# Weight loads split over pipeline trips, added early TensorE matmuls on a zero tile, and an earlier spectrum product on VectorE at the first full trip

A Trainium2 kernel in raw Bass, reviewed for correctness before it was run.

## The reference

~~~python
import numpy as np
import jax
import jax.numpy as jnp
def _softmax(x, axis=-1):
    return jax.nn.softmax(x, axis=axis)
def _gelu(x):
    return jax.nn.gelu(x, approximate=True)
def _silu(x):
    return jax.nn.silu(x)
def _sigmoid(x):
    return jax.nn.sigmoid(x)
def _layernorm(x, axis=-1, eps=1e-05):
    m = jnp.mean(x, axis=axis, keepdims=True)
    v = jnp.var(x, axis=axis, keepdims=True)
    return (x - m) / jnp.sqrt(v + eps)
def _scatter_add(tgt, idx, src, axis=0):
    return tgt.at[idx].add(src)
def _segment_sum(src, seg, n):
    return jax.ops.segment_sum(src, seg, n)
kernel_name = 'mk_xattn_ffn_d1_seqx_r8_fab4b9'
def setup_inputs(seed: int=0):
    np.random.seed(seed)
    _w = jnp.asarray
    def _rec_inputs():
        import jax
        import jax.numpy as jnp
        _rk = jax.random.key(seed)
        x = -0.000125 + 0.9999 * jax.random.normal(jax.random.fold_in(_rk, 1), (32, 64, 512), jnp.float32)
        _lenS = 64 - jax.random.randint(jax.random.fold_in(_rk, 7), (32,), 0, max(1, 64 // 4) + 1, jnp.int32)
        _lenS2 = 64 - jax.random.randint(jax.random.fold_in(_rk, 8), (32,), 0, max(1, 64 // 4) + 1, jnp.int32)
        _ctx_4096P = jax.random.normal(jax.random.fold_in(_rk, 11), (32, 16, 512), jnp.float32)
        _ctx_4096c = jax.random.dirichlet(jax.random.fold_in(_rk, 511), 0.3 * jnp.ones((16,), jnp.float32), (32, 64))
        _ctx_4096t = jnp.einsum('bsk,bkd->bsd', _ctx_4096c, _ctx_4096P)
        _ctx_4096t = _ctx_4096t * jax.lax.rsqrt(jnp.mean(jnp.square(_ctx_4096t)) + 1e-12) * 0.953939
        ctx_4096 = -1.52775e-05 + 0.999936 * (_ctx_4096t + 0.3 * jax.random.normal(jax.random.fold_in(_rk, 611), (32, 64, 512), jnp.float32))
        return (x, ctx_4096)
    x, ctx_4096 = _rec_inputs()
    def _L0_xattn_setup():
        import jax, jax.numpy as jnp
        import numpy as np
        H = 8
        C = 2
        def _autocorrelation(Q, K, V):
            B, L, D = Q.shape
            d = D // H
            q = Q.reshape(B, L, H, d).transpose(0, 2, 1, 3)
            k = K.reshape(B, L, H, d).transpose(0, 2, 1, 3)
            v = V.reshape(B, L, H, d).transpose(0, 2, 1, 3)
            qf = jnp.fft.fft(q, axis=2)
            kf = jnp.fft.fft(k, axis=2)
            corr = jnp.fft.ifft(qf * jnp.conj(kf), axis=2).real
            topk = int(C * np.log(L))
            w, idx = jax.lax.top_k(corr.transpose(0, 1, 3, 2), topk)
            w = jax.nn.softmax(w, axis=-1)
            pos = jnp.arange(L)[:, None]
            out = jnp.zeros_like(v)
            for i in range(topk):
                g = jnp.minimum(idx[:, :, None, :, i] + pos, L - 1)
                out = out + w[:, :, None, :, i] * jnp.take_along_axis(v, g, axis=2)
            return out.transpose(0, 2, 1, 3).reshape(B, L, D)
        key = jax.random.key(seed)
        k1, k2, k3 = jax.random.split(key, 3)
        B, L, D = (16, 64, 512)
        Q = jax.random.normal(k1, (B, L, D), dtype=jnp.float32)
        K = jax.random.normal(k2, (B, L, D), dtype=jnp.float32)
        V = jax.random.normal(k3, (B, L, D), dtype=jnp.float32)
        return {'Q': Q, 'K': K, 'V': V}
    _L0_xattn_all = _L0_xattn_setup()
    _L0_xattn_in = {k: v for k, v in _L0_xattn_all.items() if k in ()}
    del _L0_xattn_all
    def _L0_ffn_setup():
        import jax, jax.numpy as jnp
        import numpy as np
        HIDDEN = 512
        MOE_INTER = 128
        SHARED_INTER = 512
        NUM_EXPERTS = 16
        TOP_K = 2
        def _moe_forward(x, gate_w, w_gate_up, w_down, shared_w_gate_up, shared_w_down):
            orig_shape = x.shape
            x2 = x.reshape(-1, orig_shape[-1])
            gu_s = x2 @ shared_w_gate_up.T
            g_s, u_s = jnp.split(gu_s, 2, axis=-1)
            shared_out = jax.nn.silu(g_s) * u_s @ shared_w_down.T
            logits = x2 @ gate_w.T
            probs = jax.nn.softmax(logits, axis=-1)
            topk_vals, topk_idx = jax.lax.top_k(probs, TOP_K)
            topk_vals = topk_vals / jnp.sum(topk_vals, axis=-1, keepdims=True)
            combine = jnp.sum(jax.nn.one_hot(topk_idx, NUM_EXPERTS, dtype=x2.dtype) * topk_vals[..., None], axis=1)
            gu = jnp.einsum('th,eih->eti', x2, w_gate_up)
            g, u = jnp.split(gu, 2, axis=-1)
            act = jax.nn.silu(g) * u
            out_e = jnp.einsum('eti,ehi->eth', act, w_down)
            moe_out = jnp.einsum('eth,te->th', out_e, combine)
            return (moe_out + shared_out).reshape(orig_shape)
        key = jax.random.key(seed)
        ks = jax.random.split(key, 6)
        s = 0.02
        hidden_states = jax.random.normal(ks[0], (2, 256, HIDDEN), dtype=jnp.float32)
        gate_w = jax.random.normal(ks[1], (NUM_EXPERTS, HIDDEN), dtype=jnp.float32) * s
        w_gate_up = jax.random.normal(ks[2], (NUM_EXPERTS, 2 * MOE_INTER, HIDDEN), dtype=jnp.float32) * s
        w_down = jax.random.normal(ks[3], (NUM_EXPERTS, HIDDEN, MOE_INTER), dtype=jnp.float32) * s
        shared_w_gate_up = jax.random.normal(ks[4], (2 * SHARED_INTER, HIDDEN), dtype=jnp.float32) * s
        shared_w_down = jax.random.normal(ks[5], (HIDDEN, SHARED_INTER), dtype=jnp.float32) * s
        return {'hidden_states': hidden_states, 'gate_w': gate_w, 'w_gate_up': w_gate_up, 'w_down': w_down, 'shared_w_gate_up': shared_w_gate_up, 'shared_w_down': shared_w_down}
    _L0_ffn_all = _L0_ffn_setup()
    _L0_ffn_in = {k: v for k, v in _L0_ffn_all.items() if k in ('gate_w', 'w_gate_up', 'w_down', 'shared_w_gate_up', 'shared_w_down')}
    del _L0_ffn_all
    return {'x': x, 'ctx_4096': ctx_4096, 'L0_ffn_gate_w': _L0_ffn_in['gate_w'], 'L0_ffn_w_gate_up': _L0_ffn_in['w_gate_up'], 'L0_ffn_w_down': _L0_ffn_in['w_down'], 'L0_ffn_shared_w_gate_up': _L0_ffn_in['shared_w_gate_up'], 'L0_ffn_shared_w_down': _L0_ffn_in['shared_w_down']}
def reference(x, ctx_4096, L0_ffn_gate_w, L0_ffn_w_gate_up, L0_ffn_w_down, L0_ffn_shared_w_gate_up, L0_ffn_shared_w_down):
    import jax
    import jax.numpy as jnp
    def _L0_xattn_ref(Q, K, V):
        import jax, jax.numpy as jnp
        import numpy as np
        H = 8
        C = 2
        def _autocorrelation(Q, K, V):
            B, L, D = Q.shape
            d = D // H
            q = Q.reshape(B, L, H, d).transpose(0, 2, 1, 3)
            k = K.reshape(B, L, H, d).transpose(0, 2, 1, 3)
            v = V.reshape(B, L, H, d).transpose(0, 2, 1, 3)
            qf = jnp.fft.fft(q, axis=2)
            kf = jnp.fft.fft(k, axis=2)
            corr = jnp.fft.ifft(qf * jnp.conj(kf), axis=2).real
            topk = int(C * np.log(L))
            w, idx = jax.lax.top_k(corr.transpose(0, 1, 3, 2), topk)
            w = jax.nn.softmax(w, axis=-1)
            pos = jnp.arange(L)[:, None]
            out = jnp.zeros_like(v)
            for i in range(topk):
                g = jnp.minimum(idx[:, :, None, :, i] + pos, L - 1)
                out = out + w[:, :, None, :, i] * jnp.take_along_axis(v, g, axis=2)
            return out.transpose(0, 2, 1, 3).reshape(B, L, D)
        return _autocorrelation(Q, K, V)
    def _L0_ffn_ref(hidden_states, gate_w, w_gate_up, w_down, shared_w_gate_up, shared_w_down):
        import jax, jax.numpy as jnp
        import numpy as np
        HIDDEN = 512
        MOE_INTER = 128
        SHARED_INTER = 512
        NUM_EXPERTS = 16
        TOP_K = 2
        def _moe_forward(x, gate_w, w_gate_up, w_down, shared_w_gate_up, shared_w_down):
            orig_shape = x.shape
            x2 = x.reshape(-1, orig_shape[-1])
            gu_s = x2 @ shared_w_gate_up.T
            g_s, u_s = jnp.split(gu_s, 2, axis=-1)
            shared_out = jax.nn.silu(g_s) * u_s @ shared_w_down.T
            logits = x2 @ gate_w.T
            probs = jax.nn.softmax(logits, axis=-1)
            topk_vals, topk_idx = jax.lax.top_k(probs, TOP_K)
            topk_vals = topk_vals / jnp.sum(topk_vals, axis=-1, keepdims=True)
            combine = jnp.sum(jax.nn.one_hot(topk_idx, NUM_EXPERTS, dtype=x2.dtype) * topk_vals[..., None], axis=1)
            gu = jnp.einsum('th,eih->eti', x2, w_gate_up)
            g, u = jnp.split(gu, 2, axis=-1)
            act = jax.nn.silu(g) * u
            out_e = jnp.einsum('eti,ehi->eth', act, w_down)
            moe_out = jnp.einsum('eth,te->th', out_e, combine)
            return (moe_out + shared_out).reshape(orig_shape)
        return _moe_forward(hidden_states, gate_w, w_gate_up, w_down, shared_w_gate_up, shared_w_down)
    x = x + _L0_xattn_ref(_layernorm(x, axis=-1), ctx_4096, ctx_4096)
    x = x + _L0_ffn_ref(_layernorm(x, axis=-1), L0_ffn_gate_w, L0_ffn_w_gate_up, L0_ffn_w_down, L0_ffn_shared_w_gate_up, L0_ffn_shared_w_down)
    return x
_drawn_inputs = setup_inputs
def setup_inputs(seed=0):
    import zlib
    import numpy as np
    out = dict(_drawn_inputs(seed))
    spreads = {}
    factors = {'L0_ffn_gate_w': 4.719,
     'L0_ffn_w_gate_up': 4.378,
     'L0_ffn_w_down': 4.408,
     'L0_ffn_shared_w_gate_up': 2.816,
     'L0_ffn_shared_w_down': 2.808}
    for name, (base, spread) in spreads.items():
        noise = np.random.default_rng([zlib.crc32(name.encode()), seed]).standard_normal(out[name].shape)
        drawn = base * np.exp(spread * noise) if base else spread * noise
        out[name] = jnp.asarray(drawn.astype(out[name].dtype))
    for name, factor in factors.items():
        out[name] = (out[name] * factor).astype(out[name].dtype)
    return out
~~~

## The kernel before

This version passed the check below.

Parts that the change does not touch are left out, as marked.

~~~python
from contextlib import ExitStack
import numpy as np
import concourse.bass as bass
from concourse import mybir
F32 = mybir.dt.float32
F32R = mybir.dt.float32r
I32 = mybir.dt.int32
U32 = mybir.dt.uint32
ALU = mybir.AluOpType
ACT = mybir.ActivationFunctionType
AX = mybir.AxisListType
P = 128
SEQS, L, D = 32, 64, 512
TOKENS = SEQS * L
PAIRS = TOKENS // P
KB = D // P
TOPK = 8
SEGS = 2 * KB
E = 16
INTER = 128
SHARED = 512
SB = SHARED // P
CHOICES = 2
SLOT_TILES = (CHOICES * TOKENS + E * (P - 1)) // P
JW = SLOT_TILES + 1
RING = 4
EXPERT = KB * 2 * INTER + D
DOWN = KB * 2 * INTER
SLOT = 2 * EXPERT
ROWS_LOW, ROWS_HIGH = 4, 8
ROWS = ROWS_LOW + ROWS_HIGH
XG = 6
GROUPS = 4
GT = PAIRS // GROUPS
EPS = 1e-5
EVEN = 96
HALF = 64
TAKEN = -3.0e38
YTILES = 10
YBUFS = YTILES * CHOICES
SPLIT_FIRST = 2
# ... lines 42 to 77 left out
CONSTANTS = [
# ... lines 79 to 84 left out
EARLY = 3 + 4 * P
def constants():
    p = np.arange(P)
    values = {
# ... lines 89 to 92 left out
        "count": np.tile(p, (P, 1)), "tile_edge": np.tile(np.where(np.arange(E) > 0, P * np.arange(E), -1), (P, 1)),
# ... lines 94 to 97 left out
def build(nc, x, ctx, consts, gate, w_experts, sh_gu, sh_down, out):
    with ExitStack() as stack:
        def sb(name, shape, dt=F32):
            return stack.enter_context(nc.sbuf_tensor(name, shape, dt))
        def over(tenants):
            held = ExitStack()
            made = [held.enter_context(nc.sbuf_tensor(n, [P, w], dt)) for n, w, dt in tenants]
# ... lines 105 to 107 left out
        def sem(name):
            sems[name] = stack.enter_context(nc.semaphore(name))
# ... lines 110 to 115 left out
        x2_rows = nc.dram_tensor("x2_rows", [TOKENS, D], F32, kind="Internal").ap()
        x_slots = nc.dram_tensor("x_slots", [SLOT_TILES * P, D], F32, kind="Internal").ap()
        y_rows = nc.dram_tensor("y_rows", [SLOT_TILES * P, D], F32, kind="Internal").ap()
# ... lines 119 to 132 left out
        RAW = KB * 2 * SHARED + SB * D
# ... lines 134 to 148 left out
        xn = silu_sb[:, :]
        ctx_first = [[cut() for _ in range(2)] for _ in range(3)]
        ctx_rest = [cut() for _ in range(3)]
        products_in = [cut(), cut()]
        expz, lagw, lagwT = cut(), cut(), cut()
        out_prod = [cut(), cut()]
# ... lines 155 to 160 left out
        assert SB * P == D and GT == SB
        def tile_of(tensor, p):
            return tensor[:, bass.ds(p * D, D)]
        def act_block(m):
            return sh_act.rearrange("p (t m n) -> p t m n", t=GT, m=SB)[:, :, m]
        raw = [where[:, 0:EXPERT] for where in (x2T, spare)]
        xg = [where[:, EXPERT:EXPERT + D] for where in (x2T, spare)] + [tile_of(x2T, t) for t in range(GT, 2 * GT)]
        assert EXPERT + D <= GT * D and len(xg) == XG
        y_out = [xg_sb[:, i * D:(i + 1) * D] for i in range(2)]
# ... lines 170 to 175 left out
        def row_place(t):
            return t if t < ROWS_LOW else ROWS_LOW + (t - ROWS_LOW) % ROWS_HIGH
        def row_turn(t):
            return 1 if t < ROWS else 2
        def row_buffer(t):
            i = row_place(t)
            return rows_low[:, i * D:(i + 1) * D] if i < ROWS_LOW else shgu_sb[:, (i - ROWS_LOW) * D:(i - ROWS_LOW + 1) * D]
        def slot(e):
            return ring[:, e % RING * SLOT:(e % RING + 1) * SLOT]
        y_in = [x2T[:, i * D:(i + 1) * D] for i in range(2 * GT)]
        y_in += [ring_f32[:, i * D:(i + 1) * D] for i in range(YBUFS - 2 * GT)]
        assert (YBUFS - 2 * GT) * D <= 2 * SLOT
# ... lines 188 to 220 left out
        bank = [stack.enter_context(nc.psum_tensor(f"bank{i}", [P, D], F32)) for i in range(8)]
        ps_rest, ps_in0, ps_in1, ps_corr, ps_T, ps_w0, ps_w1, ps_out = bank
        ps_in, ps_w = (ps_in0, ps_in1), (ps_w0, ps_w1)
        ps_xgT, ps_gu, ps_y, ps_actT = bank[1:3], bank[6:8], bank[3:5], bank[5]
        ps_gate, ps_up, ps_shared = (bank[1], bank[6]), bank[2], (bank[0], bank[5], bank[3], bank[4])
        ps_rank, ps_total = bank[3], bank[4]
        early_loaded, const_loaded = sem("early_loaded"), sem("const_loaded")
        x_loaded, ctx_loaded = [sem("x_loaded0"), sem("x_loaded1")], [sem("ctx_loaded0"), sem("ctx_loaded1")]
        gate_loaded, shgu_loaded, shd_loaded = sem("gate_loaded"), sem("shgu_loaded"), sem("shd_loaded")
        x2_stored = [sem("x2_stored0"), sem("x2_stored1")]
        stats_done = [sem("x_stats_done"), sem("resid_stats_done")]
# ... lines 232 to 236 left out
        ctx_hi_ready, ctx_lo_ready = sem("ctx_hi_ready"), sem("ctx_lo_ready")
        xn_ready, x_spectrum = sem("xn_ready"), sem("x_spectrum")
        ctx_first_psum, ctx_first_ready = sem("ctx_first_psum"), sem("ctx_first_ready")
        ctx_rest_psum, ctx_rest_ready = sem("ctx_rest_psum"), sem("ctx_rest_ready")
        products_ready, corr_psum = sem("products_ready"), sem("corr_psum")
        maxima_ready, top_neg_ready, top_diff_ready = sem("maxima_ready"), sem("top_neg_ready"), sem("top_diff_ready")
        lags_marked, top_exp_ready = sem("lags_marked"), sem("top_exp_ready")
# ... lines 244 to 253 left out
        tables_ready, pos_ready = sem("tables_ready"), sem("pos_ready")
        zeros_ready, slots_zeroed = sem("zeros_ready"), sem("slots_zeroed")
        rows_loaded = [sem(f"rows_loaded{i}") for i in range(ROWS)]
        rows_scattered = [sem(f"rows_scattered{i}") for i in range(ROWS)]
# ... lines 258 to 287 left out
        WEIGHT_BLOCKS = [(i % 2, i // 2) for i in range(2 * SB)]
# ... lines 289 to 301 left out
        def _(sp):
            def load_pair(h, b):
                p = 2 * h + b
                wait(sp, ctx_rest_psum, p - 1)
                wait(sp, stats_done[0], p - 1)
                sp.dma_start(tile_of(resid, p), x[bass.ds(p * P, P), :]).then_inc(x_loaded[b], 16)
                sp.dma_start(ctx_in[b], ctx[bass.ds(p * P, P), :]).then_inc(ctx_loaded[b], 16)
            def iteration(h, b, n):
                if live(n, 2) and n != -2:
                    load_pair(h + 1, b)
                if live(n, -2):
                    p, pb = pair(h, b, -2)
                    sp.wait_ge(x2n_ready, p + 1)
                    sp.dma_start(x2_rows[bass.ds(p * P, P), :], x2n[pb]).then_inc(x2_stored[pb], 16)
                if live(n, 0):
                    for j in range(n * SLOT_TILES // PAIRS, (n + 1) * SLOT_TILES // PAIRS):
                        sp.wait_ge(zeros_ready, 1)
                        sp.dma_start(x_slots[j * P:(j + 1) * P, :], tile_of(x2T, PAIRS - 1)).then_inc(slots_zeroed, 16)
                if n == 2:
                    sp.dma_start(shgu_sb[:, :], sh_gu[:, :]).then_inc(shgu_loaded, 16)
                    sp.dma_start(shd_sb[:, :], sh_down[:, :]).then_inc(shd_loaded, 16)
            sp.dma_start(tile_of(resid, 0), x[0:P, :]).then_inc(x_loaded[0], 16)
            sp.dma_start(const_sb[:, 0:EARLY], consts[:, 0:EARLY]).then_inc(early_loaded, 16)
            sp.dma_start(ctx_in[0], ctx[0:P, :]).then_inc(ctx_loaded[0], 16)
            sp.dma_start(const_sb[:, EARLY:], consts[:, EARLY:]).then_inc(const_loaded, 16)
            sp.dma_start(gate_sb[:, :], gate[:, :]).then_inc(gate_loaded, 16)
            run(iteration)
            for b in range(2):
                sp.wait_ge(x2_stored[b], 16 * PAIRS // 2)
            for t in range(PAIRS):
                if t == ROWS_LOW:
                    sp.wait_ge(sh_up_psum, SB)
                    sp.wait_ge(weights_lo_ready, 2 * SB)
                if t >= ROWS:
                    sp.wait_ge(rows_scattered[row_place(t)], 16 * CHOICES)
                sp.dma_start(row_buffer(t), x2_rows[t * P:(t + 1) * P, :]).then_inc(rows_loaded[row_place(t)], 16)
# ... lines 338 to 350 left out
            with sp.Fori(0, PAIRS) as t:
                sp.wait_ge(y_added, t + 1)
                sp.wait_ge(sh_added, t + 1)
                sp.dma_start(out[bass.ds(t * P, P), :], tile_of(resid, t)).then_inc(out_stored, 16)
            sp.wait_ge(out_stored, 16 * PAIRS)
        @block.tensor
        def _(pe):
            mm = nc.tensor.matmul
            def split_product(ps, a, b, start, stop):
                terms = ((0, 0), (0, 1), (1, 0))
                for n, (i, k) in enumerate(terms):
                    last = mm(ps, a[i], b[k], start=start and n == 0, stop=stop and n == len(terms) - 1)
                return last
            def of_halves(halves, pick):
                return tuple(pick(half) for half in halves)
            def each_sequence(psums, w, data, width):
                for s in range(2):
                    rows = slice(s * HALF, (s + 1) * HALF)
                    last = mm(psums[s][0:width, :], w[rows, 0:width], data[rows, :], start=True, stop=True)
                return last
            def iteration(h, b, n):
                if n == 0:
                    pe.wait_ge(const_loaded, 16)
                    pe.wait_ge(gate_loaded, 16)
                if live(n, 0):
                    pe.wait_ge(products_ready, n + 1)
                    wait(pe, masked, n)
                    for c in range(KB):
                        for s in range(2):
                            at = c * P + s * L
                            last = mm(ps_corr[:, at:at + L], products_in[s][0:EVEN, c * P:(c + 1) * P], C["corr"][0:EVEN, :],
                                      start=True, stop=True)
                    last.then_inc(corr_psum, 1)
                if n == PAIRS:
                    shared_half(0, 0, 0, range(2, KB))
                if live(n, -1):
                    pe.wait_ge(lagw_ready, n)
                    wait(pe, x2T_ready, n - 2)
                    for c in range(KB):
                        cols = slice(c * P, (c + 1) * P)
                        last = nc.tensor.transpose(ps_T[:, cols], lagw[:, cols], C["identity"])
                    last.then_inc(lagwT_psum, 1)
                if n == PAIRS + 1:
                    shared_half(0, 0, 1, range(2, KB))
                    shared_half(0, 1, 0, range(2))
                if n == PAIRS + 2:
                    shared_half(0, 1, 0, range(2, 3))
                if live(n, 1):
                    pe.wait_ge(ctx_lo_ready, n + 2)
                    terms = ((0, 0), (0, 1), (1, 0))
                    for k, (i, j) in enumerate(terms):
                        for s in range(2):
                            rows = slice(s * HALF, (s + 1) * HALF)
                            last = mm(ps_in[s][:, :], matrices_halves[i][rows, 0:P], ctx_halves[j][rows, :],
                                      start=k == 0, stop=k == len(terms) - 1)
                    last.then_inc(ctx_first_psum, 1)
                if n == PAIRS - 1:
                    pe.wait_ge(shgu_loaded, 16)
                    pe.wait_ge(x2T_kept, GT)
                    shared_half(0, 0, 0, range(2))
                if live(n, -1):
                    pe.wait_ge(lagwT_ready, n)
                    wait(pe, out_products_ready, n - 1)
                    each_sequence(ps_w, C["first"], lagwT, P).then_inc(w_first_psum, 1)
                    wait(pe, ctx_rest_ready, min(n + 1, PAIRS))
                    mm(ps_rest[:, :], C["rest"], lagwT, start=True, stop=True).then_inc(w_rest_psum, 1)
                if live(n, -3):
                    pb = (n - 3) % 2
                    pe.wait_ge(x2T_ready, n - 2)
                    wait(pe, resid_ready, min(n - 1, PAIRS))
                    for c in range(KB):
                        last = mm(ps_out[:, 0:E], x2T_tile[pb][:, c * P:(c + 1) * P], gate_sb[:, c * E:(c + 1) * E],
                                  start=c == 0, stop=c == KB - 1)
                    last.then_inc(logits_psum, 1)
                if live(n, 1):
                    pe.wait_ge(xn_ready, n + 2)
                    pe.wait_ge(ctx_first_ready, n + 2)
                    each_sequence(ps_in, C["first"], xn, EVEN).then_inc(x_spectrum, 1)
                    wait(pe, w_rest_ready, n)
                    split_product(ps_rest[:, :], of_halves(matrices_halves, lambda w: w[:, P:2 * P]), ctx_halves,
                                  True, True).then_inc(ctx_rest_psum, 1)
                if n == PAIRS:
                    shared_half(0, 0, 1, range(2))
                if live(n, -1):
# ... lines 435 to 437 left out
                    for s in range(2):
                        mm(ps_out[s * HALF:(s + 1) * HALF, :], C["out_first"], out_prod[s], start=True, stop=False, skip_group_check=True)
                    pe.wait_ge(out_rest_ready, n)
                    mm(ps_out[:, :], C["out_rest"], w_rest, start=False, stop=True, skip_group_check=True).then_inc(out_psum, 1)
                if live(n, -2):
                    pe.wait_ge(x2n_ready, n - 1)
                    wait(pe, lagwT_ready, min(n, PAIRS))
                    for c in range(KB):
                        cols = slice(c * P, (c + 1) * P)
                        last = nc.tensor.transpose(ps_T[:, cols], x2n[n % 2][:, cols], C["identity"])
                    last.then_inc(x2T_psum, 1)
            def shared_tokens(g, c, where=x2T):
                cols = where[:, bass.ds(g * GT * D, GT * D)]
                return cols.rearrange("p (t c n) -> p c t n", t=GT, c=KB)[:, c]
            def shared_half(g, m, part, blocks=range(KB)):
                ps, done, read = ((ps_gate[m % 2], sh_gate_psum, sh_silu), (ps_up, sh_up_psum, sh_act_ready))[part]
                if 0 in blocks:
                    wait(pe, read, g * SB + m + part - 1)
                for c in blocks:
                    col = c * 2 * SHARED + part * SHARED + m * P
                    last = mm(ps[:, :].rearrange("p (t n) -> p t n", t=GT), shgu_sb[:, col:col + P], shared_tokens(g, c),
                              start=c == 0, stop=c == KB - 1)
                if KB - 1 in blocks:
                    last.then_inc(done, 1)
            def shared_down(g, t):
                if t == 0:
                    pe.wait_ge(sh_act_ready, (g + 1) * SB)
                for m in range(SB):
                    last = mm(ps_shared[t][:, :], sh_act[:, (t * SB + m) * P:(t * SB + m + 1) * P],
                              shd_sb[:, m * D:(m + 1) * D], start=m == 0, stop=m == SB - 1)
                last.then_inc(sh_out_psum, 1)
            def split_half(g, m, part):
# ... lines 470 to 497 left out
            def split_down_late(g, t):
                for m in range(SB):
                    split_down_part(g, t, m)
            pe.wait_ge(matrices_lo_ready, 1)
            run(iteration)
            shared_half(0, 1, 0, range(3, KB))
            pe.wait_ge(logits_ready, PAIRS)
            shared_half(0, 1, 1)
            pe.wait_ge(chosen_ready, 1)
            mm(ps_rank[:, 0:PAIRS * E], C["earlier"], chosen_any, start=True, stop=True)
            mm(ps_total[:, 0:PAIRS * E], C["ones"], chosen_any, start=True, stop=True).then_inc(counts_psum, 1)
            shared_half(0, 2, 0)
            shared_half(0, 2, 1)
            shared_half(0, 3, 0)
            shared_half(0, 3, 1)
            pe.wait_ge(shd_loaded, 16)
            shared_down(0, 0)
            shared_down(0, 1)
            pe.wait_ge(pos_ready, 1)
            shared_down(0, 2)
            shared_down(0, 3)
            for i, (part, m) in enumerate(WEIGHT_BLOCKS):
                pe.wait_ge(weights_lo_ready, i + 1)
                split_half(1, m, part)
            def transposes(j):
                pe.wait_ge(xg_loaded[j % XG], 16 * (j // XG + 1))
                wait(pe, xgT_lo_ready, j - 1)
                for c in range(KB):
                    cols = slice(c * P, (c + 1) * P)
                    last = nc.tensor.transpose(ps_xgT[j % 2][:, cols], xg[j % XG][:, cols], C["identity"])
                last.then_inc(xgT_psum, 1)
            def weights_at(j):
# ... lines 530 to 543 left out
            def down(j, at):
                pe.wait_ge(actT_lo_ready, j + 1)
                wait(pe, y_ready, j - 1)
                split_product(ps_y[j % 2][:, :], actT_halves[j % 2], of_expert(at, DOWN, D), True, True).then_inc(expert_tiles, 1)
            pe.wait_ge(down_lo_ready, SB)
            split_down_early(1)
# ... lines 550 to 586 left out
        def _(act):
# ... lines 588 to 596 left out
            def weights_hi(first, last):
                for part, m in WEIGHT_BLOCKS[first:last]:
                    copy(weight_block(shgu_hi, part, m), weight_block(shgu_sb, part, m)).then_inc(weights_hi_ready, 1)
            def iteration(h, b, n):
                if live(n, -3):
# ... lines 602 to 605 left out
                if n == PAIRS + 2:
                    act.wait_ge(x2T_ready, PAIRS)
                    act.wait_ge(slots_zeroed, 16 * SLOT_TILES)
                    copy(tile_of(x2T, PAIRS - 1), x2T_tile[(PAIRS - 1) % 2]).then_inc(x2T_kept, 1)
                if live(n, -1):
                    act.wait_ge(lagwT_psum, n)
                    wait(act, w_rest_psum, n - 1)
                    copy(lagwT, ps_T[:, :]).then_inc(lagwT_ready, 1)
                if live(n, 1):
                    act.wait_ge(ctx_first_psum, n + 2)
                    wait(act, out_products_ready, n - 1)
                    copy(ctx_first[(n + 1) % 3][0], ps_in[0][:, :])
                    copy(ctx_first[(n + 1) % 3][1], ps_in[1][:, :]).then_inc(ctx_first_ready, 1)
                if n == PAIRS + 1:
                    shared_silu(0, 0)
# ... lines 621 to 632 left out
                if live(n, -3):
                    act.wait_ge(logits_psum, n - 2)
                    copy(logits[:, (n - 3) * E:(n - 2) * E], ps_out[:, 0:E]).then_inc(logits_ready, 1)
                if live(n, -2):
                    wait(act, x2T_psum, n - 3)
                    wait(act, x2_stored[n % 2], 16 * ((n - 2) // 2))
                    normalise(1, x2n[n % 2], tile_of(resid, n - 2), n - 2, x2n_ready)
                if live(n, 1):
                    act.wait_ge(ctx_rest_psum, n + 2)
                    wait(act, out_rest_ready, n - 1)
                    copy(ctx_rest[(n + 1) % 3], ps_rest[:, :]).then_inc(ctx_rest_ready, 1)
                if live(n, 2):
                    p = n + 2
                    act.wait_ge(ctx_loaded[p % 2], 16 * (p // 2 + 1))
                    wait(act, ctx_rest_psum, p)
                    copy(ctx_halves[0], ctx_in[p % 2]).then_inc(ctx_hi_ready, 1)
                    wait(act, x_spectrum, p)
                    normalise(0, xn, tile_of(resid, p), p, xn_ready)
                if n == PAIRS - 1:
                    act.wait_ge(shgu_loaded, 16)
                    weights_hi(0, 2)
                if n == PAIRS:
                    weights_hi(2, 5)
                if n == PAIRS + 1:
                    weights_hi(5, 8)
            act.wait_ge(early_loaded, 16)
            copy(matrices_halves[0], C["context"]).then_inc(matrices_hi_ready, 1)
            run(iteration)
            def down_weights_hi(m):
                copy(shd_hi[:, m * D:(m + 1) * D], shd_sb[:, m * D:(m + 1) * D]).then_inc(down_hi_ready, 1)
            def split_tokens_hi(g, tiles=range(GT)):
                for t in tiles:
                    wait(act, sh_up_psum, g * SB if g > 1 else 0)
                    copy(tokens_hi[:, t * D:(t + 1) * D], tile_of(x2T, g * GT + t)).then_inc(tokens_hi_ready, 1)
            def split_act_hi(g, m):
                wait(act, sh_out_psum, g * GT)
# ... lines 669 to 677 left out
                nc.scalar.activation(silu_e[j % 2], ps_gu[j % 2][:, 0:INTER], ACT.Silu).then_inc(silu_ready, 1)
            def expert_act_hi(j):
                act.wait_ge(actT_psum, j + 1)
                if j >= 2:
                    act.wait_ge(expert_tiles, j)
                copy(actT_halves[j % 2][0], ps_actT[:, 0:P]).then_inc(actT_hi_ready, 1)
            def copy_y(j):
                act.wait_ge(expert_tiles, j + 2)
                wait(act, y_stored[j % 2], 16 * (j // 2))
                copy(y_out[j % 2], ps_y[j % 2][:, :]).then_inc(y_ready, 1)
            def first_experts_hi(e):
                act.wait_ge(raw_loaded[e], 16)
                copy(slot(e)[:, 0:EXPERT], raw[e]).then_inc(first_hi, 1)
            shared_silu(0, 1)
            split_tokens_hi(1)
            act.wait_ge(shd_loaded, 16)
            for m in range(SB):
                down_weights_hi(m)
            shared_silu(0, 2)
            shared_silu(0, 3)
            act.wait_ge(route_diff, 1)
            nc.scalar.activation(r_exp[:, :], r_exp[:, :], ACT.Exp).then_inc(route_exp, 1)
            for m in range(SB):
                shared_silu(1, m)
                split_act_hi(1, m)
            all_scattered(act)
            act.wait_ge(sh_out_psum, GT)
            act.wait_ge(down_lo_ready, SB)
            for e in range(SPLIT_FIRST):
                first_experts_hi(e)
            slots_hi(0)
# ... lines 709 to 729 left out
            for m in range(SB):
                shared_silu(3, m)
                split_act_hi(3, m)
        @block.vector
        def _(dve):
            tt, ts, stt = nc.vector.tensor_tensor, nc.vector.tensor_scalar, nc.vector.scalar_tensor_tensor
            def shared_multiply(g, m):
                dve.wait_ge(sh_silu, g * SB + m + 1)
                dve.wait_ge(sh_up_psum, g * SB + m + 1)
                tt(act_block(m), by_tile(ps_up[:, :]), by_tile(silu_sb[:, :]), ALU.mult).then_inc(sh_act_ready, 1)
            def moments(which, src, p):
                nc.vector.bn_stats(stats[which][:, :], src).then_inc(stats_done[which], 1)
                dve.wait_ge(stats_done[which], p + 1)
                apart(dve, dve_passed)
                nc.vector.bn_aggr(meanvar[which][:, :], stats[which][:, :]).then_inc(meanvar_ready[which], 1)
            def iteration(h, b, n):
                if live(n, -2):
                    p = n - 2
                    dve.wait_ge(out_psum, p + 1)
                    tt(tile_of(resid, p), ps_out[:, :], tile_of(resid, p), ALU.add).then_inc(resid_ready, 1)
                    dve.wait_ge(resid_ready, p + 1)
                    apart(dve, dve_passed)
                    moments(1, tile_of(resid, p), p)
                if n == PAIRS + 1:
                    shared_multiply(0, 0)
                lags, tops = segs(ps_corr[:, :]), segs(top_v[:, :])
                if live(n, 0):
                    dve.wait_ge(corr_psum, n + 1)
                    apart(dve, dve_passed)
                    for s in range(SEGS):
                        last = nc.vector.max(tops[:, s], lags[:, s])
                    last.then_inc(maxima_ready, 1)
                if live(n, 2):
                    p = n + 2
                    wait(dve, xn_ready, p)
                    dve.wait_ge(x_loaded[p % 2], 16 * (p // 2 + 1))
                    apart(dve, dve_passed)
                    moments(0, tile_of(resid, p), p)
                if live(n, -1):
                    p = n - 1
                    dve.wait_ge(w_first_psum, p + 1)
                    tt(out_prod[0], ps_w[0][:, :], ctx_first[p % 3][0], ALU.mult)
                    tt(out_prod[1], ps_w[1][:, :], ctx_first[p % 3][1], ALU.mult).then_inc(out_products_ready, 1)
                if live(n, 0):
                    dve.wait_ge(maxima_ready, n + 1)
                    dve.wait_ge(exp_ready, n + 1)
                    apart(dve, dve_passed)
                    for s in range(SEGS):
                        last = nc.vector.match_replace(lags[:, s], tops[:, s], lags[:, s], TAKEN)
                    last.then_inc(lags_marked, 1)
                    dve.wait_ge(top_exp_ready, n + 1)
                    nc.vector.reduce_sum(top_s[:, :], segs(top_e[:, :]), axis=AX.X).then_inc(top_sum_ready, 1)
                    wait(dve, lagwT_psum, n)
                    dve.wait_ge(lags_marked, n + 1)
                    stt(lagw, ps_corr[:, :], TAKEN, expz, ALU.is_equal, ALU.mult).then_inc(masked, 1)
                    dve.wait_ge(top_sum_ready, n + 1)
                    nc.vector.reciprocal(top_r[:, :], top_s[:, :]).then_inc(top_r_ready, 1)
                if live(n, 1):
                    dve.wait_ge(x_spectrum, n + 2)
                    for s in range(2):
                        last = tt(products_in[s][0:EVEN, :], ps_in[s][0:EVEN, :], ctx_first[(n + 1) % 3][s][0:EVEN, :], ALU.mult)
                    last.then_inc(products_ready, 1)
                if n == -2:
                    dve.wait_ge(matrices_hi_ready, 1)
                    tt(matrices_halves[1], C["context"], matrices_halves[0].bitcast(F32), ALU.subtract).then_inc(matrices_lo_ready, 1)
                    dve.wait_ge(ctx_hi_ready, 1)
                    tt(ctx_halves[1], ctx_in[0], ctx_halves[0].bitcast(F32), ALU.subtract).then_inc(ctx_lo_ready, 1)
            run(iteration)
            dve.wait_ge(const_loaded, 16)
            steps = [0]
            def then(ins):
                steps[0] += 1
                ins.then_inc(route_step, 1)
                dve.wait_ge(route_step, steps[0])
            def by_expert(ap):
                return ap.rearrange("p (t e) -> p t e", e=E)
            def expert_major(ap):
# ... lines 807 to 827 left out
            def shared_add(g, t):
                dve.wait_ge(sh_out_psum, g * GT + t + 1)
                dst = tile_of(resid, g * GT + t)
                tt(dst, ps_shared[t][:, :], dst, ALU.add).then_inc(sh_added, 1)
            dve.wait_ge(counts_psum, 1)
            dve.wait_ge(x2_stored[1], 16 * PAIRS // 2)
            totals3, cumul3 = expert_major(totals), expert_major(cumul)
            then(nc.vector.tensor_copy(totals3, by_expert(ps_total[:, 0:PAIRS * E]).rearrange("p t e -> p e t")))
            then(nc.vector.tensor_tensor_scan(cumul, C["ones"][:, 0:1].to_broadcast([P, E * PAIRS]), totals, 0.0, ALU.mult, ALU.add))
            nc.vector.memset(e_before[:, 0:1], 0.0)
            then(nc.vector.tensor_copy(e_before[:, 1:E], cumul3[:, 0:E - 1, PAIRS - 1]))
# ... lines 839 to 841 left out
            then(nc.vector.reduce_sum(e_tiles[:, :], edges, axis=AX.X))
            then(nc.vector.tensor_tensor_scan(e_cum[:, :], C["ones"][:, 0:E], e_tiles[:, :], 0.0, ALU.mult, ALU.add))
            then(tt(e_start[:, :], e_cum[:, :], e_tiles[:, :], ALU.subtract))
            shared_multiply(0, 1)
            then(stt(e_start[:, :], e_start[:, :], float(P), e_before[:, :], ALU.mult, ALU.subtract))
            then(tt(cumul, cumul, totals, ALU.subtract))
            then(tt(cumul3, cumul3, over(e_start[:, :], [P, E, PAIRS], 2), ALU.add))
            then(tt(by_expert(totals), by_expert(ps_rank[:, 0:PAIRS * E]), cumul3.rearrange("p e t -> p t e"), ALU.add))
            pos = pos_f[:, :].rearrange("p (k t) -> p k t", k=CHOICES)
            for k in range(CHOICES):
                then(tt(route_tmp, chosen[k], totals, ALU.mult))
                then(nc.vector.reduce_sum(pos[:, k], by_expert(route_tmp), axis=AX.X))
            nc.vector.tensor_copy(pos_i[:, :], pos_f[:, :]).then_inc(pos_ready, 1)
# ... lines 855 to 864 left out
            then(nc.vector.tensor_scalar(tile_slot[:, :], tile_i[:, :], RING - 1, None, ALU.bitwise_and))
            nc.vector.tensor_scalar(tile_at[:, :], tile_slot[:, :], float(SLOT), None, ALU.mult).then_inc(tables_ready, 1)
            shared_multiply(0, 3)
            def add_result(turn):
                t, k = turn // CHOICES, turn % CHOICES
                dst = tile_of(resid, t)
                if k == 0:
                    dve.wait_ge(y_gathered[t % YTILES], 16 * CHOICES * (t // YTILES + 1))
                    stt(dst, y_in[turn % YBUFS], r_w[:, t:t + 1], dst, ALU.mult, ALU.add).then_inc(y_half_added, 1)
                else:
                    dve.wait_ge(y_half_added, t + 1)
                    stt(dst, y_in[turn % YBUFS], r_w[:, PAIRS + t:PAIRS + t + 1], dst, ALU.mult, ALU.add).then_inc(y_added, 1)
            def add_results(first, last):
                for turn in range(first, last):
# ... lines 879 to 882 left out
            def split_tokens_lo(g, tiles=range(GT)):
                for t in tiles:
                    rest(tile_of(x2T_lo, g * GT + t), tile_of(x2T, g * GT + t), tokens_hi[:, t * D:(t + 1) * D],
                         tokens_lo_ready, tokens_hi_ready, (g - 1) * GT + t + 1)
            def split_act_lo(g, m):
                cols = slice(m * D, (m + 1) * D)
                rest(by_tile(act_halves[1][:, cols]), act_block(m), by_tile(act_halves[0][:, cols]),
                     act_lo_ready, act_hi_ready, (g - 1) * SB + m + 1)
            def slots_lo(j):
# ... lines 892 to 894 left out
            def expert_multiply(j):
                dve.wait_ge(silu_ready, j + 1)
                wait(dve, actT_psum, j - 1)
                tt(act_sb[j % 2], ps_gu[j % 2][:, INTER:2 * INTER], silu_e[j % 2], ALU.mult).then_inc(act_ready, 1)
            def expert_act_lo(j):
                rest(actT_halves[j % 2][1], ps_actT[:, 0:P], actT_halves[j % 2][0], actT_lo_ready, actT_hi_ready, j + 1)
            def down_weights_lo(m):
                cols = slice(m * D, (m + 1) * D)
                rest(shd_lo[:, cols], shd_sb[:, cols], shd_hi[:, cols], down_lo_ready, down_hi_ready, m + 1)
            def first_experts_lo(e):
                hi, lo = (slot(e)[:, half * EXPERT:(half + 1) * EXPERT] for half in range(2))
# ... lines 906 to 912 left out
            then(nc.vector.reciprocal(wts[:, 0], r_sum[:, :]))
            then(tt(wts[:, 1], r_exp[:, :], wts[:, 0], ALU.mult))
            for t in range(GT):
                shared_add(0, t)
# ... lines 917 to 958 left out
        def _(pool):
            def root(which, p):
                tt = nc.gpsimd.tensor_tensor
                pool.wait_ge(meanvar_ready[which], p + 1)
                wait(pool, (xn_ready, x2n_ready)[which], p)
                tt(negmean[which][:, :], meanvar[which][:, 0:1], C["minus_one"], ALU.mult)
                tt(veps[which][:, :], meanvar[which][:, 1:2], C["eps"], ALU.add).then_inc(veps_ready[which], 1)
                pool.wait_ge(veps_ready[which], p + 1)
                tt(rstd[which][:, :], veps[which][:, :], C["minus_half"], ALU.pow).then_inc(root_ready[which], 1)
                pool.wait_ge(root_ready[which], p + 1)
                tt(shift[which][:, :], negmean[which][:, :], rstd[which][:, :], ALU.mult).then_inc(rstd_ready[which], 1)
            def rest(dst, src, hi, done, hi_ready, value):
                pool.wait_ge(hi_ready, value)
# ... lines 972 to 975 left out
            def iteration(h, b, n):
# ... lines 977 to 979 left out
                if live(n, 0):
                    pool.wait_ge(maxima_ready, n + 1)
                    tops = segs(top_v[:, :])
                    tt(top_neg[:, :].unsqueeze(2), tops[:, :, 0:1], C["minus_one"].unsqueeze(1).to_broadcast([P, SEGS, 1]), ALU.mult).then_inc(top_neg_ready, 1)
                    tt(segs(top_e[:, :]), tops, tops[:, :, 0:1].to_broadcast([P, SEGS, TOPK]), ALU.subtract).then_inc(top_diff_ready, 1)
                if live(n, 2):
                    root(0, n + 2)
                if live(n, -3) and n != PAIRS + 2:
                    pool.wait_ge(x2T_ready, n - 2)
                    nc.gpsimd.tensor_copy(tile_of(x2T, n - 3), x2T_tile[(n - 3) % 2]).then_inc(x2T_kept, 1)
                if live(n, -1):
                    pool.wait_ge(w_rest_ready, n)
                    tt(w_rest, w_rest, ctx_rest[(n - 1) % 3], ALU.mult).then_inc(out_rest_ready, 1)
                if live(n, 0):
                    pool.wait_ge(masked, n + 1)
                    pool.wait_ge(top_r_ready, n + 1)
                    w = segs(lagw)
                    tt(w, w, top_r[:, :].unsqueeze(2).to_broadcast([P, SEGS, L]), ALU.mult).then_inc(lagw_ready, 1)
                if live(n, 2) and n != -2:
                    p = n + 2
# ... lines 1000 to 1005 left out
                if n == PAIRS + 1:
                    weights_lo(5, 8)
            nc.gpsimd.memset(tile_of(x2T, PAIRS - 1), 0.0).then_inc(zeros_ready, 1)
            pool.wait_ge(early_loaded, 16)
            run(iteration)
# ... lines 1011 to 1047 left out
def kernel(x, ctx_4096, L0_ffn_gate_w, L0_ffn_w_gate_up, L0_ffn_w_down, L0_ffn_shared_w_gate_up, L0_ffn_shared_w_down):
# ... lines 1049 to 1066 left out
    args = [nc.dram_tensor(n, a.shape, F32, kind="ExternalInput").ap() for n, a in arrays.items()]
    out = nc.dram_tensor("result", (TOKENS, D), F32, kind="ExternalOutput").ap()
# ... lines 1069 to 1072 left out
~~~

## The change

The shared FFN weights are loaded in 512-column pieces, one per pipeline trip, so that one large transfer no longer competes with the loads of `x` and `ctx`. During trips -1 to 1 TensorE runs a few matmuls on a tile of zeros, so that it stays busy while the pipeline fills. At trip 0 VectorE forms the next pair's spectrum product before marking the current lags, so that TensorE gets its next operand earlier.

~~~diff
--- before.py
+++ after.py
@@ -316,11 +316,14 @@
                 if live(n, 0):
                     for j in range(n * SLOT_TILES // PAIRS, (n + 1) * SLOT_TILES // PAIRS):
                         sp.wait_ge(zeros_ready, 1)
                         sp.dma_start(x_slots[j * P:(j + 1) * P, :], tile_of(x2T, PAIRS - 1)).then_inc(slots_zeroed, 16)
-                if n == 2:
-                    sp.dma_start(shgu_sb[:, :], sh_gu[:, :]).then_inc(shgu_loaded, 16)
-                    sp.dma_start(shd_sb[:, :], sh_down[:, :]).then_inc(shd_loaded, 16)
+                if 2 <= n < 2 + 2 * SB:
+                    cols = slice((n - 2) * D, (n - 1) * D)
+                    sp.dma_start(shgu_sb[:, cols], sh_gu[:, cols]).then_inc(shgu_loaded, 16)
+                if 2 + 2 * SB <= n < 2 + 3 * SB:
+                    cols = slice((n - 2 - 2 * SB) * D, (n - 1 - 2 * SB) * D)
+                    sp.dma_start(shd_sb[:, cols], sh_down[:, cols]).then_inc(shd_loaded, 16)
             sp.dma_start(tile_of(resid, 0), x[0:P, :]).then_inc(x_loaded[0], 16)
             sp.dma_start(const_sb[:, 0:EARLY], consts[:, 0:EARLY]).then_inc(early_loaded, 16)
             sp.dma_start(ctx_in[0], ctx[0:P, :]).then_inc(ctx_loaded[0], 16)
             sp.dma_start(const_sb[:, EARLY:], consts[:, EARLY:]).then_inc(const_loaded, 16)
@@ -371,8 +374,13 @@
             def iteration(h, b, n):
                 if n == 0:
                     pe.wait_ge(const_loaded, 16)
                     pe.wait_ge(gate_loaded, 16)
+                if -1 <= n <= 1:
+                    pe.wait_ge(zeros_ready, 1)
+                    zeros = tile_of(x2T, PAIRS - 1)
+                    for _ in range(4 if n == -1 else 2):
+                        mm(ps_out[:, :], zeros[:, 0:P], zeros, start=True, stop=True)
                 if live(n, 0):
                     pe.wait_ge(products_ready, n + 1)
                     wait(pe, masked, n)
                     for c in range(KB):
@@ -404,9 +412,9 @@
                             last = mm(ps_in[s][:, :], matrices_halves[i][rows, 0:P], ctx_halves[j][rows, :],
                                       start=k == 0, stop=k == len(terms) - 1)
                     last.then_inc(ctx_first_psum, 1)
                 if n == PAIRS - 1:
-                    pe.wait_ge(shgu_loaded, 16)
+                    pe.wait_ge(shgu_loaded, 16 * 2 * SB)
                     pe.wait_ge(x2T_kept, GT)
                     shared_half(0, 0, 0, range(2))
                 if live(n, -1):
                     pe.wait_ge(lagwT_ready, n)
@@ -509,9 +517,9 @@
             shared_half(0, 2, 0)
             shared_half(0, 2, 1)
             shared_half(0, 3, 0)
             shared_half(0, 3, 1)
-            pe.wait_ge(shd_loaded, 16)
+            pe.wait_ge(shd_loaded, 16 * SB)
             shared_down(0, 0)
             shared_down(0, 1)
             pe.wait_ge(pos_ready, 1)
             shared_down(0, 2)
@@ -648,9 +656,9 @@
                     copy(ctx_halves[0], ctx_in[p % 2]).then_inc(ctx_hi_ready, 1)
                     wait(act, x_spectrum, p)
                     normalise(0, xn, tile_of(resid, p), p, xn_ready)
                 if n == PAIRS - 1:
-                    act.wait_ge(shgu_loaded, 16)
+                    act.wait_ge(shgu_loaded, 16 * 2 * SB)
                     weights_hi(0, 2)
                 if n == PAIRS:
                     weights_hi(2, 5)
                 if n == PAIRS + 1:
@@ -689,9 +697,9 @@
                 act.wait_ge(raw_loaded[e], 16)
                 copy(slot(e)[:, 0:EXPERT], raw[e]).then_inc(first_hi, 1)
             shared_silu(0, 1)
             split_tokens_hi(1)
-            act.wait_ge(shd_loaded, 16)
+            act.wait_ge(shd_loaded, 16 * SB)
             for m in range(SB):
                 down_weights_hi(m)
             shared_silu(0, 2)
             shared_silu(0, 3)
@@ -741,8 +749,14 @@
                 nc.vector.bn_stats(stats[which][:, :], src).then_inc(stats_done[which], 1)
                 dve.wait_ge(stats_done[which], p + 1)
                 apart(dve, dve_passed)
                 nc.vector.bn_aggr(meanvar[which][:, :], stats[which][:, :]).then_inc(meanvar_ready[which], 1)
+            def products(n):
+                if live(n, 1):
+                    dve.wait_ge(x_spectrum, n + 2)
+                    for s in range(2):
+                        last = tt(products_in[s][0:EVEN, :], ps_in[s][0:EVEN, :], ctx_first[(n + 1) % 3][s][0:EVEN, :], ALU.mult)
+                    last.then_inc(products_ready, 1)
             def iteration(h, b, n):
                 if live(n, -2):
                     p = n - 2
                     dve.wait_ge(out_psum, p + 1)
@@ -769,8 +783,10 @@
                     p = n - 1
                     dve.wait_ge(w_first_psum, p + 1)
                     tt(out_prod[0], ps_w[0][:, :], ctx_first[p % 3][0], ALU.mult)
                     tt(out_prod[1], ps_w[1][:, :], ctx_first[p % 3][1], ALU.mult).then_inc(out_products_ready, 1)
+                if n == 0:
+                    products(n)
                 if live(n, 0):
                     dve.wait_ge(maxima_ready, n + 1)
                     dve.wait_ge(exp_ready, n + 1)
                     apart(dve, dve_passed)
@@ -783,13 +799,10 @@
                     dve.wait_ge(lags_marked, n + 1)
                     stt(lagw, ps_corr[:, :], TAKEN, expz, ALU.is_equal, ALU.mult).then_inc(masked, 1)
                     dve.wait_ge(top_sum_ready, n + 1)
                     nc.vector.reciprocal(top_r[:, :], top_s[:, :]).then_inc(top_r_ready, 1)
-                if live(n, 1):
-                    dve.wait_ge(x_spectrum, n + 2)
-                    for s in range(2):
-                        last = tt(products_in[s][0:EVEN, :], ps_in[s][0:EVEN, :], ctx_first[(n + 1) % 3][s][0:EVEN, :], ALU.mult)
-                    last.then_inc(products_ready, 1)
+                if n != 0:
+                    products(n)
                 if n == -2:
                     dve.wait_ge(matrices_hi_ready, 1)
                     tt(matrices_halves[1], C["context"], matrices_halves[0].bitcast(F32), ALU.subtract).then_inc(matrices_lo_ready, 1)
                     dve.wait_ge(ctx_hi_ready, 1)
~~~

## The check

The check is the build for the chip, then a run in the instruction-level simulator with its race detector on. The run must end, and the outputs must be finite and agree with the reference within bounds. The ways it can end:

A. it passes
B. a data race: two accesses to the same memory (SBUF, PSUM or DRAM) that nothing orders, a PSUM bank conflict among them
C. a semaphore race: a wait that different increments can meet, or an increment or clear that is not ordered with a wait and can change what the wait sees
D. deadlock or hang: instructions wait on each other for ever, whether the build finds the cycle, the simulator stops, or the run times out
E. NaN or inf turns up in an output or on the way
F. wrong values: finite, but they differ from the reference by more than the check allows
G. a read of memory that was never written or still holds another tile's data, or an access out of bounds
H. the build refuses the kernel: no space, an operand or instruction that the hardware rules do not allow, or a check of the builder such as low-precision accumulation
I. the chip stops the program with an error

## The review, before the run

`n` must be a Python integer over unrolled trips -2 to 18: `range(n * SLOT_TILES // PAIRS, ...)` needs distinct integers for the 47 slot tiles.

**Piecewise weight loads.**
- `shgu_sb` has KB·2·SHARED = 4096 columns. Trips 2 to 9 write `(n - 2) * D` to `(n - 1) * D`, which is 0 to 4096 without a gap.
- `shd_sb` has 2048 columns, and trips 10 to 13 cover 0 to 2048.
- The increments are 8·16 = 128 and 4·16 = 64. PE and ACT wait for `16 * 2 * SB` = 128 and `16 * SB` = 64. Only the totals are waited for, so the out-of-order completion of DMAs that share a semaphore cannot satisfy a wait early. `slots_zeroed` already works this way.
- GpSimd and VectorE reach these weights through the ACT copies (`down_hi_ready` for the down weights), so they inherit the order. A leftover wait for 16 in an omitted line is the only risk; all four visible waits were updated.
- SP issues the last `shgu` piece after `x2n_ready` reaches 8, and PE first needs it at trip 15. The last `shd` piece goes out at trip 13, and its waits come after the trips. There is no cycle.
- Later loads cannot hit earlier tenants of that space. `row_buffer` reuses `shgu_sb` only after `sh_up_psum` and `weights_lo_ready`.

**Zero matmuls.**
- The operand is `tile_of(x2T, PAIRS - 1)`, written by the GpSimd memset that increments `zeros_ready`. PE waits for it. The memset precedes every wait in the visible GpSimd code, so it cannot block.
- The next writer of that tile is ACT at trip 18, after `act.wait_ge(x2T_ready, PAIRS)`. That follows `x2T_psum`, which PE raises long after these matmuls. The Trainium skill, "TensorE: Matmul & The Clock Gate", says that matmuls start and end in program order, so the reads are covered.
- Shapes are [128,128] and [128,512] into one 512-column bank. `shared_half` uses the same kind of operands.
- The target is `ps_out`, bank 7. Its first real write is at trip 1, later in PE order, with `start=True` on both halves. DVE first reads it at trip 2 after `out_psum`, and ACT reads logits from trip 3. No reader overlaps the added writes, and no open accumulation group is cut.

**The moved product, which deserves the least trust.** At trip 0 DVE waits for `x_spectrum` = 2 before `match_replace`.
- PE trip 0 needs `products_ready` ≥ 1 (DVE trip -1), `ctx_lo_ready` ≥ 2 (GpSimd trip -1), `xn_ready` ≥ 2 (ACT trip -1) and `ctx_first_ready` ≥ 2.
- The last comes from ACT trip 0, whose `ctx_first` copies stand before the elided block where the exponentials must be. None of these needs DVE's lag marking at trip 0, so there is no deadlock. `maxima_ready` is raised before the product, so the exponentials also proceed.
- Overwriting `products_in`: PE's correlation reads of trip 0 precede `x_spectrum` in PE order.
- Reading `ps_in`: PE rewrites it at trip 1 only after `products_ready` ≥ 2, raised by this product.
- Overwriting `ps_corr` at trip 1: `products_ready` no longer implies that DVE has finished with the bank. `wait(pe, masked, n)` still requires `masked` ≥ 1, raised by the `stt` that reads `ps_corr`. That `stt` follows `lags_marked` and `exp_ready`, so `match_replace` and ACT's exponential read are finished too.
- `top_v`, `top_e` and `lagw` at trip 1: the first two follow `corr_psum` = 2, hence `masked` = 1 and DVE order. `lagw` still waits for `lagwT_psum`.
- Counts: `products(n)` runs exactly once for each live trip, at `n == 0` or at `n != 0`, so `products_ready` still ends at 16.

**Numerics.** No arithmetic changes. The zero products are overwritten before any read.

Chances: A 93%, B 2.5%, C 1%, D 1.5%, E 0.3%, F 0.7%, G 0.4%, H 0.5%, I 0.1%.

Forecast: A

## The result

The version passed the check. It also gave the right result on a Trainium2 chip.

## An earlier try

An earlier version of this change failed with a data race:

~~~text
PsumBankConflict: PSUM bank conflict (core 0): DVE READ(bank7) and the earlier PE WRITE(bank7) both use PSUM bank 7, partitions 0-31, and nothing orders them: the earlier instruction is PE instruction #69 and engine DVE is only synchronized with PE instructions through #67. Two engines may not access one 2048-byte PSUM bank within the same 32-partition quadrant at the same time, reads included and whether or not their bytes overlap (here partitions 0-127 on PE and 0-127 on DVE): the bank is one single-ported RAM per partition and the hardware does not arbitrate. On trn2 the NEFF runs to completion and NRT reports TRAINIUM_NC_ERROR_TYPE_PSUM_COLLISION (NRT_EXEC_COMPLETED_WITH_ERR, code 1004), a colliding read can return corrupted data and a colliding Activation or DVE write is mostly dropped; measured for every pairing of a PE write, an Activation read or write and a DVE read or write in one block, clean across quadrants and across banks. Order the two with a semaphore wait, or put them on different banks. (neuron-cc's scheduler fences such pairs, in a pass concourse does not run; Tile serializes the accesses to each PSUM bank.)
[cut]
~~~

From that version to this one:

~~~diff
--- before.py
+++ after.py
@@ -369,19 +369,19 @@
             def each_sequence(psums, w, data, width):
                 for s in range(2):
                     rows = slice(s * HALF, (s + 1) * HALF)
                     last = mm(psums[s][0:width, :], w[rows, 0:width], data[rows, :], start=True, stop=True)
                 return last
             def iteration(h, b, n):
                 if n == 0:
                     pe.wait_ge(const_loaded, 16)
                     pe.wait_ge(gate_loaded, 16)
-                if -1 <= n <= 2:
+                if -1 <= n <= 1:
                     pe.wait_ge(zeros_ready, 1)
                     zeros = tile_of(x2T, PAIRS - 1)
                     for _ in range(4 if n == -1 else 2):
                         mm(ps_out[:, :], zeros[:, 0:P], zeros, start=True, stop=True)
                 if live(n, 0):
                     pe.wait_ge(products_ready, n + 1)
                     wait(pe, masked, n)
                     for c in range(KB):
                         for s in range(2):
~~~

## Which parts matter

Each of these was run through the same check:

- the change without its part at lines 320 to 322 (from `if n == 2:`) of the kernel before: deadlocked ("DeadlockException: Deadlock detected! / simulate(): machine quiescent with 8 timeline(s) still parked — deadlock: /   core 0 I-10063: parked on SemWait { wait: SyncWait { sync_type: semaphore, id: 147, ant_name: Some("w_rest_ready"), wait_mode: sem_ge_imm, wait_value: Some(15), wait_reg: None }, receive_overhead_ns: 35 }")
- the change without its part at lines 375 to 408 (from `if live(n, 0):`) of the kernel before: passed the check
- the change without its part at lines 652 to 693 (from `act.wait_ge(shgu_loaded, 16)`) of the kernel before: passed the check

## Why

The zero matmuls write `ps_out`, which is bank 7, behind `pe.wait_ge(zeros_ready, 1)` alone. Nothing in that block waits for a reader of the bank. In trips -1 to 1 it needs no such wait, because the bank has had no reader yet.

With `-1 <= n <= 1` the last of them open PE's trip 1. The first real write, the `C["out_first"]` pair, comes later in that trip with `start=True` on both halves, and the `C["out_rest"]` matmul then raises `out_psum`. VectorE's first read is in its trip 2, after `dve.wait_ge(out_psum, p + 1)` with p = 0. That wait covers all earlier PE work.

The earlier try ran the block at trip 2 as well. In PE order those matmuls directly follow the one that raises `out_psum` in trip 1, and VectorE's trip-2 read waits for that same increment. The write and the read may therefore overlap.

The tool's numbers fit when PE's matmuls and transposes are counted from 1:
- Trip -1 has 4 + 6 + 2 + 3 = 15.
- Trip 0 has 2 + 8 + 6 + 2 + 3 = 21.
- Trip 1 has 2 + 8 + 4 + 6 + 2 + 1 + 2 + 3 + 3 = 31.

The sum is 67, so #67 is the `out_rest` matmul, and #68 and #69 are the two zero matmuls of trip 2. The logits write in trip 3 shows the missing guard: `wait(pe, resid_ready, min(n - 1, PAIRS))`.

The piecewise loads end at 8·16 = 128 and 4·16 = 64, which the raised waits ask for. Leaving out only SP's part, so that `shgu_loaded` stops at 16, deadlocked. In PE's trip 15, `pe.wait_ge(shgu_loaded, 16 * 2 * SB)` stands before the 15th `w_rest_psum`, so PE never reaches that increment. The printed wait for `w_rest_ready` ≥ 15 fits GpSimd's `pool.wait_ge(w_rest_ready, n)` at trip 15. The line that raises `w_rest_ready` is left out above, so that link is inferred. The cause is a starved count; no circle of waits is needed.

Two other runs passed. One dropped the zero matmuls together with PE's raised `shgu_loaded` wait, so the zero matmuls are not needed for the result. The other put ACT's two waits back to 16. For `shgu_sb` the code explains that pass. ACT's `act.wait_ge(logits_psum, n - 2)` at trip 15 asks for 13, PE raises the 13th after its own wait for 128 in trip 15, and ACT's wait comes before its weight copies.

For PE's lowered wait, and for ACT's wait of 16 on `shd_loaded`, no such chain through another engine's earlier wait for the full total of that semaphore is visible. The Trainium skill, "DMA: Bandwidth & Descriptors", says that completion is not FIFO per issuing engine and that in-flight DMAs sharing a semaphore can meet a low wait early. The full totals are the counts that do not depend on this. Why the check accepted 16 in these two places is not settled.

The earlier product at trip 0 removes an order that VectorE's program used to give: `products_ready` = 2 no longer means that VectorE has finished with `ps_corr`. `wait(pe, masked, n)` still holds PE's trip-1 correlation until the `stt` that reads the bank is done. The wait for `x_spectrum` = 2, which now stands before the lag marking, closes no circle, because PE's trip-0 spectrum asks nothing of VectorE's lag marking in that trip. Dropping the `masked` wait should expose `ps_corr` (not run). No run leaves out the VectorE move, so this part rests on the code and the passing result.

## On a chip

This version also gave the right result on a Trainium2 chip, with the full totals in its waits. The two passing runs with lowered waits were runs of the simulator check, and neither shows that a wait for 16 on a semaphore shared by several loads is safe on a chip. Whether the added matmuls and split loads save time is not shown by anything above.

## The review in hindsight

The forecast was right. The deciding step was on bank 7: "Its first real write is at trip 1, later in PE order", with "DVE first reads it at trip 2 after `out_psum`". That is the boundary on which the earlier try failed.

The review did not say that the margin is a single trip, nor that the block has no wait on a reader. It gave the least trust to the moved product, while the earlier try had failed in the zero matmuls. Asking what one more trip would do, with `out_psum` already raised and no `resid_ready` wait in the block, could have moved that ranking.

It also called a leftover wait for 16 in an omitted line "the only risk" of the piecewise loads. Two runs with waits lowered to 16 passed, so a leftover wait of that kind can pass this check. The count of 128 and 64 against the totals was sound, and the deadlocked run shows what happens when the increments fall short of the raised waits.

## What to carry to other kernels

When filler work writes a PSUM bank that a pipeline also uses, find the first real write of that bank and the first read by another engine. Check that the filler ends before both in the order of the writing engine; if it does not, check that it waits for the readers as the real writers do, and that it cuts no open accumulation group and overwrites no result still to be read. When one load is split into pieces on one semaphore, change the increments and every wait together and wait for the full total: too few increments starve the waiter, and a wait that is too low may pass the check unnoticed. When an instruction is moved earlier, list what its semaphore used to imply by program order and find another wait for each item.
